# A change to a kernel

A Trainium2 kernel in raw Bass. Each change is traced through the code before it is run; then its result is given, and at the end why.

## The inputs

The reference program's inputs, by name, type and shape:

~~~text
x: float32 [3125, 128]
src: int32 [100000]
dst: int32 [100000]
edge_attr_32: float32 [100000, 32]
edge_type_8: int32 [100000]
edge_weight: float32 [100000]
L0_gnn_weight: float32 [128, 128]
L0_gnn_bias: float32 [128]
L0_gnn_bn_gamma: float32 [128]
L0_gnn_bn_beta: float32 [128]
L1_gnn_weight: float32 [8, 128, 128]
L2_gnn_att: float32 [8, 32]
L3_gnn_Wq: float32 [128, 128]
L3_gnn_bq: float32 [128]
L3_gnn_Wk: float32 [128, 128]
L3_gnn_bk: float32 [128]
L3_gnn_Wv: float32 [128, 128]
L3_gnn_bv: float32 [128]
L3_gnn_We: float32 [32, 8]
L3_gnn_be: float32 [8]
L3_gnn_Wo: float32 [128, 128]
L3_gnn_bo: float32 [128]
~~~

## The kernel

This version passes the check below. Parts that the changes do not touch are left out, as marked.

~~~python
import concourse.bass as bass
from concourse import mybir
from contextlib import ExitStack
F32 = mybir.dt.float32
BF16 = mybir.dt.bfloat16
I32 = mybir.dt.int32
ALU = mybir.AluOpType
ACT = mybir.ActivationFunctionType
AXX = mybir.AxisListType.X
ENG = mybir.EngineType
P = 128
N = 3125
F = 128
E = 100000
EF = 32
NREL = 8
HEADS = 8
HD = F // HEADS
# ... lines 19 to 25 stand in the diff
NKEY = 64
PADKEY = NKEY * NKEY - 1
BODY = 16
QUAD = 4
HALF = 8
T = -(-(E // P + 1 + NB) // BODY) * BODY
# ... lines 32 to 37 left out
ATT = 16
ATT_BUFS = 5
ATT_STEPS = 2 * ATT_BUFS
ATT_ROUNDS = EC // ATT // ATT_STEPS
GROUPS = P * EC // P
# ... lines 43 to 50 left out
QUADS = SPAN // QUAD
DEEP = 4
ENDS = 6
# ... lines 54 to 60 stand in the diff
    ctx = ExitStack()
    with ctx:
        def sb(name, shape, dt=F32):
            return ctx.enter_context(nc.sbuf_tensor(name, shape, dt))
        def sem(name):
            return ctx.enter_context(nc.semaphore(name))
        def dram(name, shape, dt=F32):
            return nc.dram_tensor(name, shape, dt, kind="Internal").ap()
        rec = dram("rec", [P * EC, REC])
        rec2 = dram("rec2", [P * EC, REC])
# ... lines 71 to 76 left out
        work = sb("work", [P, T * REC])
        scores = sb("scores", [P, T * HEADS])
        flags = sb("flags", [P, CE + 2], BF16)
        X = sb("X", [P, NB, F])
# ... lines 81 to 86 left out
        maps = sb("maps", [P, T], I32)
        end_maps = sb("end_maps", [P, 2 * NH], I32)
        idx_a = sb("idx_a", [P, T + BODY], I32)
        idx_b = sb("idx_b", [P, T + BODY], I32)
        idx_ring = sb("idx_ring", [P, SPAN], I32)
        ident_w = sb("ident_w", [P, P + 2 * HEADS])
        node_no_i = sb("node_no_i", [P, 1], I32)
        node_no = sb("node_no", [P, 1])
        ones = sb("ones", [P, P])
        lower = sb("lower", [P, P])
        iota = sb("iota", [P, P])
        iota_i = sb("iota_i", [P, P], I32)
        thr = sb("thr", [P, NKEY])
        head_mask = sb("head_mask", [P, HEADS])
        att_col = sb("att_col", [P, 2])
# ... lines 102 to 109 stand in the diff
        wqkv = sb("wqkv", [P, 3, F])
        wo = sb("wo", [P, F])
        vecs = sb("vecs", [P, 7, F])
        hT = sb("hT", [P, 2, F])
        col = sb("col", [P, 8, NB])
        cum = sb("cum", [P, 2, 28])
        tot = sb("tot", [P, NKEY])
        totc = sb("totc", [P, NKEY])
        base = sb("base", [P, NKEY])
        below = sb("below", [NBX, 4])
        rounded = sb("rounded", [NBX, 3], I32)
        rounded_f = sb("rounded_f", [NBX, 3])
        n_tiles = sb("n_tiles", [NBX, 2])
        first_tile = sb("first_tile", [NBX, 2])
        end_tile = sb("end_tile", [NBX, 2])
        shift = sb("shift", [NBX, 1])
        bounds = sb("bounds", [NBX, 3])
        diag = sb("diag", [NBX, 3, NBX])
# ... lines 128 to 133 left out
        vio = sb("vio", [P, 4])
# ... lines 135 to 140 left out
        psA = ctx.enter_context(nc.psum_tensor("psA", [P, HALF, 256], F32))
        psT = ctx.enter_context(nc.psum_tensor("psT", [P, 2, QUAD, P], F32))
        psG = ctx.enter_context(nc.psum_tensor("psG", [P, 2, QUAD, P], F32))
        onehot_t = onehot[:, 2, :, :].rearrange("p (a b) c -> p a b c", b=QUAD)
        recs = work[:, 0:EC * REC].rearrange("p (c w) -> p c w", w=REC)
# ... lines 146 to 149 left out
        sc_t = scores[:, :].rearrange("p (t h) -> p t h", h=HEADS)
# ... lines 151 to 179 left out
        dst_i = scores[:, 0:EC].bitcast(I32)
        src_i = scores[:, EC:2 * EC].bitcast(I32)
        typ_i = scores[:, 2 * EC:3 * EC].bitcast(I32)
        w_in = scores[:, 3 * EC:4 * EC]
        key = scores[:, 4 * EC:5 * EC]
        hit = scores[:, 5 * EC:6 * EC]
        cnt = scores[:, 6 * EC:7 * EC]
        key_i = scores[:, 7 * EC:8 * EC].bitcast(I32)
# ... lines 188 to 196 stand in the diff
        sort_rec = acc[:, :, :].rearrange("p b f -> p (b f)")[:, EC:EC + HALF * REC].rearrange(
            "p (c w) -> p c w", w=REC)
        dst_id = acc[:, :, :].rearrange("p b f -> p (b f)")[:, 0:T]
# ... lines 200 to 203 left out
        tile_no_i = tile_no.bitcast(I32)
        place_t = acc[:, :, :].rearrange("p b f -> p (b f)")[:, 3 * T:4 * T].bitcast(I32)
        place_t2 = idx_a[:, 0:T]
        def bc(ap, n):
            return ap.rearrange("p (k o) -> p k o", o=1).to_broadcast([ap.shape[0], ap.shape[1], n])
        def rep(ap, n):
            return ap.rearrange("p (o k) -> p o k", o=1).to_broadcast([ap.shape[0], n, ap.shape[1]])
        def blocks_of(engine, row, first, n):
            _, regs = nc.values_load_multi_w_load_instructions(
                maps[row:row + 1, bass.ds(first, n)], engines=[engine], min_val=0, max_val=NB,
                skip_runtime_bounds_check_because="the tile map points to blocks 0 to NB")
# ... lines 215 to 222 stand in the diff
        iota_set = sem("iota_set")
        dve_consts = sem("dve_consts")
        attr_in = [sem(f"attr_in{i}") for i in range(ATT_BUFS)]
# ... lines 226 to 245 left out
        gap_out = sem("gap_out")
        tail_out = sem("tail_out")
# ... lines 248 to 255 stand in the diff
        slot = [sem(f"slot{i}") for i in range(BODY)]
        quad_out = [sem(f"quad_out{i}") for i in range(QUADS)]
# ... lines 258 to 281 left out
        h_t = sem("h_t")
# ... lines 283 to 355 left out
        def span_sum(h, t, n):
            return {8: psA[:, 4 * (h % 2), :], 4: psA[:, 4 * (h % 2) + 2 * (t // 4 % 2), :],
                    2: psT[:, t // 2 % 2, :, :].rearrange("p a b -> p (a b)"),
                    1: psG[:, t % 2, :, :].rearrange("p a b -> p (a b)")}[n]
        def field_out(copy, engine, i):
            engine.wait_ge(group_t, i + 1)
            k = min(P, T - (i // 4) * P)
            ts = slice((i // 4) * P, (i // 4) * P + k)
# ... lines 364 to 368 left out
            else:
                h = 4 * (i % 4 - 2)
                ins = copy(sc_t[:, ts, h:h + 4].rearrange("p t h -> p h t"), ps)
            ins.then_inc(field_copy[i % 2], 1)
        def pout(b):
# ... lines 374 to 386 stand in the diff
            with sp.Fori(0, EC // ATT // ATT_BUFS - 1) as g:
                for i in range(ATT_BUFS):
                    sp.wait_ge(attr_t, g * ATT_BUFS + (i + 1))
                    sp.dma_start(attr[0:EP, i, :, :],
                                 attr_d[:, bass.ds(g * (ATT_BUFS * ATT) + (i + ATT_BUFS) * ATT, ATT), :])\
                        .then_inc(attr_in[i], 16)
            sp.wait_ge(recs_set, 1)
            sp.dma_start(rec.rearrange("(p c) w -> p (c w)", c=EC), work[:, 0:EC * REC]).then_inc(rec_out, 16)
# ... lines 395 to 397 left out
            with sp.If(unsorted):
                sp.wait_ge(so_pass, 1)
                sp.dma_start(work[:, 0:EC * REC], rec2.rearrange("(p c) w -> p (c w)", c=EC)).then_inc(so_in, 16)
# ... lines 401 to 407 stand in the diff
                sp.dma_start(msg_seq[:, h, :, :].rearrange("p s w -> p (s w)"),
                             msgs_p[:, bass.ds(first * MSG, HALF * MSG)]).then_inc(msg_in[h], 16)
# ... lines 410 to 412 left out
            with sp.Fori(0, ROUNDS - 1) as g:
# ... lines 414 to 421 left out
            def write_back(n, rows):
                g0 = at_slot[f"{n}a"]
                with sp.Fori(0, BODIES) as g:
                    for k in range(4):
                        for j in range(QUAD):
                            sp.wait_ge(slot[4 * k + j], g * 16 + (g0 + 16))
                        sp.dma_start(rows_seq[:, bass.ds(g * (BODY * F) + 4 * k * F, QUAD * F)]
                                     .rearrange("p (s w) -> p s w", w=F), rows(k)).then_inc(wb[k], 16)
# ... lines 430 to 461 left out
            sp.dma_start(out[(NB - 1) * P:N, :], X[0:NLAST, NB - 1, :]).then_inc(out_done, 16)
            sp.wait_ge(out_done, 32)
        @block.gpsimd
        def _(pool):
            def weigh(n):
                pool.wait_ge(ring_free, n - 1)
                with pool.Fori(0, ROUNDS) as g:
                    for h in range(RING):
# ... lines 470 to 473 left out
                        nc.gpsimd.tensor_tensor(
                            wgt_ring[:, h, :, 0:F].rearrange("p s (h d) -> p s h d", d=HD),
                            seq_ring[:, h, :, :].rearrange("p s (h d) -> p s h d", d=HD),
                            ex.rearrange("p s (h o) -> p s h o", o=1).to_broadcast([P, HALF, HEADS, HD]),
                            ALU.mult).then_inc(wgt_rdy, 1)
# ... lines 479 to 481 left out
            nc.gpsimd.iota(iota_i[:], pattern=[[1, P]], base=0, channel_multiplier=0).then_inc(iota_set, 1)
            nc.gpsimd.iota(node_no_i[:], pattern=[[1, 1]], base=0, channel_multiplier=1).then_inc(iota_set, 1)
            nc.gpsimd.iota(tile_no_i, pattern=[[1, T]], base=0, channel_multiplier=0).then_inc(iota_set, 1)
            pool.wait_ge(iota_set, 6)
            nc.gpsimd.affine_select(out=ident_w[:], in_=ident_w[:], compare_op=ALU.not_equal, fill=1.0,
                                    base=HEADS, pattern=[[-1, P + 2 * HEADS]], channel_multiplier=1)\
                .then_inc(iota_set, 1)
            nc.gpsimd.affine_select(out=lower[:], in_=lower[:], compare_op=ALU.is_gt, fill=0.0, base=0,
                                    pattern=[[1, P]], channel_multiplier=-1).then_inc(iota_set, 1)
            nc.gpsimd.affine_select(out=head_mask[:], in_=head_mask[:], compare_op=ALU.is_ge, fill=0.0, base=0,
                                    pattern=[[-HD, HEADS]], channel_multiplier=1).then_inc(iota_set, 1)
            pool.wait_ge(iota_set, 9)
            nc.gpsimd.affine_select(out=head_mask[:], in_=head_mask[:], compare_op=ALU.is_ge, fill=0.0,
# ... lines 495 to 515 stand in the diff
                nc.gpsimd.indirect_dma_start(
                    msgs, bass.IndirectOffsetOnAxis(ap=gap_i[:, 0, b:b + 1], axis=0),
                    bn[:, :, :].rearrange("p a f -> p (a f)")[:, 0:MSG], None,
# ... lines 519 to 521 left out
            with pool.If(unsorted):
                pool.wait_ge(rec_out, 16)
                for n, target in enumerate((rec2, rec)):
                    pool.wait_ge(so_place, n + 1)
                    c0, s0 = n * 2 * (EC // HALF), n * 16 * HALF * (EC // HALF)
                    with pool.Fori(0, EC // HALF) as g:
                        nc.gpsimd.tensor_copy(sort_rec, recs[:, bass.ds(g * HALF, HALF), :]).then_inc(so_copy, 1)
                        nc.gpsimd.tensor_copy(idx_ring[:, 0:HALF], place_i[:, bass.ds(g * HALF, HALF)])\
# ... lines 530 to 576 left out
            for n, ph, table, ring in ((2, "2a", gat_table, gat_ring), (3, "3a", kv_table, kv_ring)):
# ... lines 578 to 581 left out
                with pool.Fori(0, BODIES) as g:
# ... lines 583 to 588 left out
                                ring[:, s, :], None, table,
                                bass.IndirectOffsetOnAxis(ap=idx_ring[:, s:s + 1], axis=0)).then_inc(slot[s], 16)
                if n > 1:
# ... lines 592 to 621 stand in the diff
                    nc.scalar.activation(H2[:, nodes_part(i), :], H[:, nodes_part(i), :], ACT.Square)\
                        .then_inc(squared, 1)
            def std(n):
# ... lines 625 to 627 left out
            def transpose_out(n, b):
                act.wait_ge(h_t, n * NB + b + 1)
                nc.scalar.activation(hT[:, b % 2, :], psT[:, b % 2, 0, :], ACT.Copy).then_inc(h_t_sb, 1)
            def onehots_out(ph, g, k):
                act.wait_ge(tr_done, g * 4 + (at_turn[ph] + k + 1))
                nc.scalar.activation(onehot_t[:, k % 2, :, :], psT[:, k % 2, :, :], ACT.Copy).then_inc(oht_rdy, 1)
            def indices(idx, first, s):
                nc.scalar.activation(idx_ring[:, s:s + QUAD], idx[:, bass.ds(first, QUAD)], ACT.Copy)\
                    .then_inc(idx_rdy, 1)
            def feed_deep():
                for k in range(QUADS):
                    indices(idx_b, 4 * k, 4 * k)
                with act.Fori(0, ROUNDS - 1) as g:
# ... lines 641 to 658 left out
            def exps_behind(n):
                act.wait_ge(ring_free, n - 1)
                with act.Fori(0, ROUNDS) as g:
                    for h in range(RING):
                        act.wait_ge(agg, g * SPAN + (at_agg[f"{n}b"] + (h + 1 - RING) * HALF))
                        nc.scalar.activation(wgt_ring[:, h, :, F:F + HEADS],
# ... lines 665 to 670 stand in the diff
                    transpose_out(0, b + 1)
                act.wait_ge(h_mm, b + 1)
                nc.scalar.activation(nodes[:, b, :], pout(b)[:, 0:F], ACT.Copy).then_inc(h_out, 1)
            act.wait_ge(work_zero, 1)
            def attr_out(g, i):
                act.wait_ge(attr_t, g * ATT_STEPS + (i + 1))
                if not isinstance(g, int) or i >= 2:
                    act.wait_ge(attr_mm, g * ATT_STEPS + (i - 1))
                nc.scalar.activation(onehot_t[:, i % 2, :, 0:EP], psT[:, i % 2, :, 0:EP], ACT.Copy)\
# ... lines 680 to 687 stand in the diff
            biases_out(ATT_ROUNDS - 1, ATT_STEPS - 1)
            for i in range(1, 4 * TC, 2):
                field_out(nc.scalar.copy, act, i)
            with act.Fori(0, BODIES) as g:
                for k in range(DEEP):
                    act.wait_ge(tr_done, g * DEEP + (k + 1))
                    nc.scalar.activation(onehot_tq[:, k, :, :], ps_turn[k], ACT.Copy).then_inc(oht_rdy, 1)
# ... lines 695 to 699 left out
            for b in range(NB):
# ... lines 701 to 705 left out
                nc.scalar.activation(rel_stage[:, b % 2, 0:512], pout(b)[:, 0:512], ACT.Copy)\
# ... lines 707 to 723 left out
        def _(pe):
            def node_products(n, weights):
                pe.wait_ge(h_rdy, n + 1)
                nc.tensor.transpose(psT[:, 0, 0, :], H[:, 0, :], ident).then_inc(h_t, 1)
                for b in range(NB):
                    if b + 1 < NB:
                        nc.tensor.transpose(psT[:, (b + 1) % 2, 0, :], H[:, b + 1, :], ident).then_inc(h_t, 1)
# ... lines 731 to 782 left out
            def weighted_sums(n):
                with pe.Fori(0, ROUNDS) as g:
# ... lines 785 to 791 left out
            def carries(d):
                pe.wait_ge(edge_in, 2 * d + 3)
                nc.tensor.matmul(psG[0:1, 0, 0, :], MAXS[:, CE - 1:CE] if d % 2 == 0 else MAXS[:, 0:1], ident,
                                 start=True, stop=True).then_inc(edge_mm, 1)
                pe.wait_ge(edge_in, 2 * d + 4)
                sh = 0 if d % 2 == 0 else 2 * HEADS
                nc.tensor.matmul(psG[:, 1, 0, 0:1], carried[0:1, sh:sh + P], ones[0:1, 0:1],
# ... lines 799 to 805 stand in the diff
                for j in range(QUAD):
                    ins = nc.tensor.transpose(
                        psT[:, i % 2, j, 0:EP],
                        attr[0:EP, i % ATT_BUFS, 4 * j:4 * j + 4, :].rearrange("p c f -> p (c f)"),
                        ident[0:EP, 0:EP])
# ... lines 811 to 823 stand in the diff
            for m in range(2):
                for i in range(2):
                    nc.tensor.matmul(base_ps[0:NBX, 2, 2 * m + i:2 * m + i + 1], cum[:, m, i:i + NBX],
                                     ones[:, 0:1], start=True, stop=True)
            nc.tensor.matmul(base_ps[:, 1, 0:2], ones[:], vio[:, 2:4], start=True, stop=True).then_inc(base_mm, 1)
            pe.wait_ge(map_col, 1)
            nc.tensor.matmul(base_ps[0:NBX, 2, 0:2], lower[0:NBX, 0:NBX], n_tiles[:], start=True, stop=True)\
# ... lines 831 to 833 left out
            nc.tensor.matmul(base_ps[:, 0, 0:NB], ones[0:NBX, :], diag[:, 0, 0:NB], start=False, stop=True)
            nc.tensor.matmul(base_ps[:, 1, 0:2 * NBX], ones[0:NBX, :],
                             diag[:, 1:3, :].rearrange("p a b -> p (a b)"), start=True, stop=True).then_inc(base_mm, 1)
            attr_rounds(pe, 2, ATT_ROUNDS, attr_transposes, bias_products)
            bias_products(ATT_ROUNDS - 1, ATT_STEPS - 1)
# ... lines 839 to 861 left out
            for i in range(4 * TC):
# ... lines 863 to 867 left out
                rows = group_rows[c].rearrange("p (e w) -> p e w", w=REC)
# ... lines 869 to 884 left out
            with pe.Fori(0, BODIES) as g:
                regs = blocks_of(ENG.PE, 0, g * BODY, BODY)
                for k in range(DEEP):
                    turn(g * DEEP + (k + 2), k + 2)
                    pe.wait_ge(oht_rdy, g * DEEP + (k + 1))
                    for j in range(QUAD):
                        ins = nc.tensor.matmul(ps_got[k][:, j, :], onehot_tq[:, k, j, :],
                                               nodes[:, bass.ds(regs[QUAD * k + j], 1), :], start=True, stop=True)
                    ins.then_inc(got, 1)
            pe.wait_ge(edge_in, 2)
            nc.tensor.matmul(psG[0:1, 0, 0, :], chunk_ends[:, 2:3], ident, start=True, stop=True)
            nc.tensor.matmul(psG[0:1, 0, 1, :], chunk_ends[:, 3:4], ident, start=True, stop=True).then_inc(edge_mm, 1)
            with pe.Fori(0, ROUNDS) as g:
# ... lines 898 to 902 left out
            for i, src in enumerate((H, H2)):
                if i == 0:
                    pe.wait_ge(bn_in, 1)
                for b in range(NB):
                    if i == 1 and b in (0, nodes_part(1).start):
                        pe.wait_ge(squared, squares_at["bn"] + (1 if b == 0 else 2))
                    k = NLAST if b == NB - 1 else P
# ... lines 910 to 915 stand in the diff
                    pe.wait_ge(oh_rdy, g * QUADS + (at_oh["1"] + k + 1))
                    pe.wait_ge(quad_in[k], g * (16 * QUAD) + 16 * QUAD)
# ... lines 918 to 923 left out
            fetch("2a", lambda r: s_dst[:, bass.ds(r, 1), :], HEADS)
# ... lines 925 to 929 left out
            node_products(3, [wqkv[:, :, :]])
            fetch("3a", lambda r: nodes[:, bass.ds(r, 1), :], F)
# ... lines 932 to 938 left out
        def _(dve):
            V = nc.vector
            sc = scores[:, :].rearrange("p (c j h) -> p c j h", c=CH, h=HEADS)
            def drain():
                dve.drain()
            def one_hots(first, k):
                V.tensor_tensor(onehot[:, k % 2, 0:QUAD, :], rep(iota[:, :], QUAD),
                                bc(dst_local[:, bass.ds(first, QUAD)], P), ALU.is_equal).then_inc(oh_rdy, 1)
            def one_hots_deep(first, k):
                V.tensor_tensor(onehot_q[:, k % DEEP, :, :], rep(iota[:, :], QUAD),
                                bc(dst_local[:, bass.ds(first, QUAD)], P), ALU.is_equal).then_inc(oh_rdy, 1)
# ... lines 950 to 970 left out
            def layernorm(n):
# ... lines 972 to 983 left out
                V.tensor_scalar(col[:, 3, :], col[:, 2, :], 1.0 / F, LN_EPS, ALU.mult, ALU.add).then_inc(ln_var, 1)
# ... lines 985 to 987 left out
                V.scalar_tensor_tensor(H, H, 0.0, bc(col[:, 5, :], F), ALU.max, ALU.mult).then_inc(h_rdy, 1)
# ... lines 989 to 1026 left out
            def weighted(n):
                ph = f"{n}b"
                def prepare(g, h):
                    b, first = h % AHEAD, g * SPAN + h * HALF
                    V.tensor_tensor(onehot[:, b, :, :], rep(iota[:, :], HALF),
                                    bc(dst_local[:, bass.ds(first, HALF)], P), ALU.is_equal).then_inc(oh_rdy, 1)
                dve.wait_ge(oh_rdy, at_oh[ph])
                block_sums(ph, 0, F + HEADS, prepare)
            def shares(eps_op):
# ... lines 1036 to 1039 left out
                drain()
                V.tensor_tensor(H.rearrange("p b (h d) -> p b h d", d=HD),
                                acc[:, 0:NB, 0:F].rearrange("p b (h d) -> p b h d", d=HD),
# ... lines 1043 to 1054 stand in the diff
            V.memset(zeros, 0.0)
            V.memset(place, 0.0)
            V.memset(vio[:], 0.0)
# ... lines 1058 to 1061 left out
            V.tensor_copy(iota[:], iota_i[:])
            V.tensor_copy(map_rhs, tile_no_i)
            drain()
# ... lines 1065 to 1093 stand in the diff
            V.tensor_copy(key, key_i).then_inc(counts_set, 1)
            dve.wait_ge(base_mm, 1)
            V.tensor_scalar(flag[:, 0:1], base_ps[:, 1, 0:1], 0.5, None, ALU.is_gt)
            V.tensor_copy(below[:], base_ps[0:NBX, 2, 0:4])
# ... lines 1098 to 1125 left out
            V.scalar_tensor_tensor(end_tile[:], ident[0:NBX, NB:NB + 1].to_broadcast([NBX, 2]), 1e6, end_tile[:],
                                   ALU.mult, ALU.add).then_inc(map_col, 1)
# ... lines 1128 to 1140 left out
            V.scalar_tensor_tensor(gap[:, 0, :], gap[:, 2, :], float(T), gap[:, 3, :], ALU.mult, ALU.add)
            drain()
            V.scalar_tensor_tensor(gap[:, 0, :], gap[:, 0, :], -float(PLACES), gap[:, 1, :], ALU.add, ALU.mult)
            drain()
            V.tensor_scalar(gap_i[:, 0, :], gap[:, 0, :], float(PLACES), None, ALU.add).then_inc(gap_set, 1)
            def places(n):
                with dve.Fori(0, n) as b:
                    V.tensor_scalar(hit, key, iota[:, bass.ds(b, 1)], None, ALU.is_equal)
                    drain()
                    V.tensor_tensor_scan(cnt, hit, zeros, base[:, bass.ds(b, 1)], ALU.add, ALU.add)
                    drain()
                    V.tensor_tensor(cnt, cnt, hit, ALU.mult)
                    drain()
                    V.tensor_tensor(place, place, cnt, ALU.add)
# ... lines 1155 to 1182 stand in the diff
            with dve.If(unsorted):
                dve.wait_ge(rec_out, 16)
                for n in range(2):
                    if n:
                        dve.wait_ge(so_in, 16)
                    V.tensor_copy(dst_i, recs[:, :, D_])
                    V.memset(place, 0.0)
                    drain()
                    if n:
                        V.tensor_scalar(key_i, dst_i, 6, None, ALU.arith_shift_right)
                    else:
                        V.tensor_scalar(key_i, dst_i, NKEY - 1, None, ALU.bitwise_and)
                    drain()
                    V.tensor_copy(key, key_i)
                    drain()
                    with dve.Fori(0, NKEY) as b:
                        V.tensor_scalar(hit, key, iota[:, bass.ds(b, 1)], 0.0, ALU.is_equal, ALU.add,
                                        accum_out=tot[:, bass.ds(b, 1)])
                        drain()
                    V.tensor_tensor_scan(totc[:], tot[:], zeros[:, 0:NKEY], 0.0, ALU.add, ALU.add)
# ... lines 1203 to 1205 left out
                    V.tensor_scalar(base[:], psG[:, 1, 0, 0:NKEY], -1.0, None, ALU.add)
                    drain()
                    places(NKEY)
                    V.tensor_copy(place_i, place).then_inc(so_place, 1)
# ... lines 1210 to 1215 stand in the diff
            for m in range(2):
                V.tensor_scalar(map_tmp[0:NBX, :], tile_no[0:NBX, :], first_tile[:, m:m + 1], None, ALU.is_ge)
                V.tensor_scalar(map_tmp2[0:NBX, :], tile_no[0:NBX, :], end_tile[:, m:m + 1], None, ALU.is_lt)
                drain()
                V.tensor_tensor(map_tmp[0:NBX, :], map_tmp[0:NBX, :], map_tmp2[0:NBX, :], ALU.mult)
                drain()
                V.tensor_scalar(map_rhs[0:NBX, :], map_tmp[0:NBX, :], node_no[0:NBX, :], None, ALU.mult)\
                    .then_inc(map_col, 1)
                dve.wait_ge(map_mm, 2 + m)
                if m == 0:
                    for c in range(TC):
                        k = min(P, T - c * P)
                        V.scalar_tensor_tensor(group_f[0:k, c:c + 1], node_no[0:k, :], float(c * P),
                                               psG[0:k, 1, 3, c:c + 1], ALU.add, ALU.add)
# ... lines 1230 to 1233 left out
                    V.tensor_copy(vio[:, 1:2], zeros[:, 0:1]).then_inc(map_set, 1)
# ... lines 1235 to 1270 left out
            V.tensor_scalar(idx_a[:, 0:T], fields[:, 0, :], float(PLACES), None, ALU.add).then_inc(tiles_set, 1)
            V.tensor_copy(by_chunk, dst_id.rearrange("p (c j o) -> p c j o", c=CH, o=1)
                          .to_broadcast([P, CH, CT, HEADS])).then_inc(mv_rdy, 1)
# ... lines 1274 to 1278 left out
            V.tensor_tensor(flags[:, 0:1], chunk_ends[:, 0:1], psG[:, 0, 0, 0:1], ALU.not_equal)
            V.tensor_tensor(flags[:, CE:CE + 1], chunk_ends[:, 1:2], psG[:, 0, 0, 1:2], ALU.not_equal)
# ... lines 1281 to 1283 left out
            def messages(g):
                for k in range(QUADS):
# ... lines 1286 to 1289 left out
                    V.tensor_tensor(msg_ring[:, 4 * k:4 * k + 4, 0:F], ps_got[k % DEEP],
                                    bc(weight[:, bass.ds(g * SPAN + 4 * k, QUAD)], F), ALU.mult)
                    V.tensor_copy(msg_ring[:, 4 * k:4 * k + 4, F], src_f[:, bass.ds(g * SPAN + 4 * k, QUAD)])
                    V.tensor_copy(idx_ring[:, 4 * k:4 * k + 4], idx_a[:, bass.ds(g * SPAN + 4 * k, QUAD)])\
                        .then_inc(quad_rdy, 1)
# ... lines 1295 to 1300 stand in the diff
            V.tensor_reduce(chunk_ends[:, 2:3], flags[:, 0:CE], AXX, ALU.min)
            V.tensor_reduce(chunk_ends[:, 3:4], flags[:, 1:CE + 1], AXX, ALU.min).then_inc(edge_in, 1)
            dve.wait_ge(edge_mm, 2)
            V.tensor_copy(link[0:1, :, :], psG[0:1, 0, 0:2, :])
# ... lines 1305 to 1307 left out
            def prepare(g, h):
                b, first = h % AHEAD, g * SPAN + h * HALF
                dve.wait_ge(msg_in[h % RING], g * 16 + 16 * (h // RING + 1))
                V.tensor_tensor(src_local[:, b * HALF:(b + 1) * HALF], msg_seq[:, h % RING, :, F],
                                block_lo[:, bass.ds(first, HALF)], ALU.subtract).then_inc(src_sub, 1)
                dve.wait_ge(src_sub, g * RING + (h + 1))
                V.tensor_tensor(onehot[:, b, :, :], rep(iota[:, :], HALF),
                                bc(src_local[:, b * HALF:(b + 1) * HALF], P), ALU.is_equal).then_inc(oh_rdy, 1)
            dve.wait_ge(oh_rdy, at_oh["0b"])
            block_sums("0b", 32, F, prepare)
            V.tensor_tensor(H, acc[:, 0:NB, 0:F], rep(vecs[:, 0, :], NB), ALU.add).then_inc(bn_in, 1)
# ... lines 1319 to 1326 left out
            V.tensor_scalar(bn[:, 1, :], psG[:, 0, 0, :], 1.0 / N, LN_EPS, ALU.mult, ALU.add).then_inc(bn_var, 1)
# ... lines 1328 to 1356 left out
            V.tensor_tensor(X[:, :, :], X[:, :, :], acc[:, 0:NB, 0:F], ALU.add).then_inc(acc_used, 1)
# ... lines 1358 to 1365 left out
            with dve.Fori(0, BODIES) as g:
                for k in range(4):
# ... lines 1368 to 1377 left out
                    V.scalar_tensor_tensor(sc_t[:, bass.ds(g * BODY + 4 * k, QUAD), :], sums, 0.2, sums,
                                           ALU.mult, ALU.max).then_inc(quad_rdy, 1)
# ... lines 1380 to 1389 left out
            V.tensor_copy(carry[:, 0:1], ones[:, 0:1]).then_inc(ring_free, 1)
# ... lines 1391 to 1406 left out
            with dve.Fori(0, BODIES) as g:
                for k in range(4):
# ... lines 1409 to 1415 left out
                    V.tensor_tensor(prod.rearrange("p (s w) -> p s w", w=F), psG[:, k % 2, :, :],
                                    kv_ring[:, 4 * k:4 * k + 4, 0:F], ALU.mult).then_inc(prod_rdy, 1)
# ... lines 1418 to 1422 left out
                    V.scalar_tensor_tensor(scores[:, at], raw, float(HD) ** -0.5, MAXS[:, at],
                                           ALU.mult, ALU.add).then_inc(quad_rdy, 1)
# ... lines 1425 to 1434 left out
            V.tensor_copy(carry[:, 0:1], ones[:, 0:1]).then_inc(ring_free, 1)
# ... lines 1436 to 1438 left out
            V.tensor_tensor(X[:, :, :], X[:, :, :], rep(vecs[:, 6, :], NB), ALU.add).then_inc(h_rdy, 1)
# ... lines 1440 to 1458 left out
~~~

## The check

Each version is built for the chip and then run in the instruction-level simulator with its race detector on. The run must end, and the outputs must be finite and agree with the reference within bounds. A version can fail by a data race, a semaphore race, a deadlock, NaN or inf, wrong values, a read of memory that it has not written, or a refusal by the build. The simulator fills memory that was never written with NaN and refuses most reads of bytes that still belong to an earlier tile. The race detector takes semaphore waits and drains, with what follows from them, as order. Queue order serves between TensorE's matmuls and transposes, except in the row-tile case below; on another engine it does not order a compute instruction's write after an earlier compute instruction's read, whatever the distance. It also counts as data races, when nothing orders them, two engines on one PSUM bank and 32-partition quadrant, reads included; two matmuls from different row tiles of one tiling mode into one bank and quadrant; and two Pool instructions in which different Q7 cores both read or both write the same 16 partitions, the cores being counted from each operand's start partition. A wait on an engine's compute instruction covers its earlier compute instructions. Most reads of SBUF or PSUM bytes last written under another tensor's name are refused, padding included.

## Change 1, to the kernel above

~~~diff
--- before.py
+++ after.py
@@ -19,7 +19,9 @@
 NB = -(-N // P)
 NBX = NB + 1
 NLAST = N - (NB - 1) * P
+NLAST16 = 48
 EP = 125
+EP16 = 112
 EC = E // EP
 REC = 16
 D_, S_, T_, W_, POS_, EE_ = 0, 1, 2, 3, 4, 8
@@ -54,7 +56,8 @@
 AHEAD = 3
 ROUNDS = T // SPAN
 MG = -(-CT // QUAD)
-N_CONSTS = 6 + 7 + 2 * QUAD + 2 * HEADS
+N_FIRST = 1 + QUAD
+N_CONSTS = 5 + 7 + 1 + 2 * HEADS
 assert EP * EC == E and T % CH == 0 and EC % (2 * ATT * ATT_BUFS) == 0 and NB % 2 == 1 and T * REC * 4 <= 56 * 1024
 assert CE * CH == T * P and 2 * CE <= T * REC and ROUNDS * SPAN == T and RING % 2 == RING % AHEAD == 0
 def gnn(nc, a, out):
@@ -102,8 +105,7 @@
         att_blk = sb("att_blk", [P, 2 * HEADS])
         s_dst = sb("s_dst", [P, NBX, HEADS])
         we_blk = sb("we_blk", [P, QUAD * HEADS])
-        be_row = sb("be_row", [1, QUAD * HEADS])
-        be_step = sb("be_step", [1, ATT * HEADS])
+        be = sb("be", [P, HEADS])
         attr = sb("attr", [P, ATT_BUFS, ATT, EF])
         w0 = sb("w0", [P, F])
         w_rel = sb("w_rel", [P, NREL, F])
@@ -188,9 +190,9 @@
         zeros = onehot[:, :, :, :].rearrange("p a b c -> p (a b c)")[:, 0:EC]
         place = onehot[:, :, :, :].rearrange("p a b c -> p (a b c)")[:, EC:2 * EC]
         flat_acc = acc[:, :, :].rearrange("p b f -> p (b f)")
-        hits = hit, key_i.bitcast(F32)
-        ranks = cnt, flat_acc[:, T:T + EC]
-        picked = flat_acc[:, 0:EC], flat_acc[:, 3 * T:3 * T + EC]
+        hits = hit, key_i.bitcast(F32), flat_acc[:, 0:EC]
+        ranks = [psA[:, 4 * i:4 * i + 4, :].rearrange("p a b -> p (a b)")[:, 0:EC] for i in range(2)]
+        unused = [hits[0], hits[1], flat_acc[:, 0:EC], flat_acc[:, 3 * T:3 * T + EC]]
         base_ps = psA[:, 2:4, :].rearrange("p a (b c) -> p (a b) c", c=P)
         ident = ident_w[:, HEADS:HEADS + P]
         place_i = acc[:, :, :].rearrange("p b f -> p (b f)")[:, 0:EC].bitcast(I32)
@@ -215,8 +217,11 @@
             return regs
         pads_set = sem("pads_set")
         edges_in = sem("edges_in")
+        first_in = sem("first_in")
         consts_in = sem("consts_in")
         x_in = sem("x_in")
+        nxt_in = sem("nxt_in")
+        rest_in = sem("rest_in")
         row_zero = sem("row_zero")
         work_zero = sem("work_zero")
         work_free = sem("work_free")
@@ -248,8 +253,7 @@
         group_in = [sem(f"group_in{i}") for i in range(TC)]
         group_t = sem("group_t")
         field_copy = [sem(f"field_copy{i}") for i in range(2)]
-        picked_set = sem("picked_set")
-        place_add = sem("place_add")
+        be_add = sem("be_add")
         bias_out = sem("bias_out")
         bias_in = sem("bias_in")
         tiles_set = sem("tiles_set")
@@ -374,13 +378,18 @@
             return psA[:, 4 * (b % 2):4 * (b % 2) + 4, :].rearrange("p a b -> p (a b)")
         @block.sync
         def _(sp):
+            def edge_rows(dst, name, done):
+                for rows in (slice(0, EP16), slice(EP16, EP)):
+                    sp.dma_start(dst[rows, :], a[name].rearrange("(p c) -> p c", c=EC)[rows, :]).then_inc(done, 16)
             sp.wait_ge(pads_set, 1)
-            for dst, name in ((dst_i, "dst"), (src_i, "src"), (typ_i, "edge_type_8")):
-                sp.dma_start(dst[0:EP, :], a[name].rearrange("(p c) -> p c", c=EC)).then_inc(edges_in, 16)
-            sp.dma_start(w_in[0:EP, :], a["edge_weight"].rearrange("(p c) -> p c", c=EC)).then_inc(edges_in, 16)
+            edge_rows(dst_i, "dst", edges_in)
+            edge_rows(src_i, "src", edges_in)
+            sp.wait_ge(pads_set, 3)
             with nc.allow_non_contiguous_dma("one element of each partition's successor"):
                 sp.dma_start(nxt[0:EP - 1, 0:1], a["dst"].rearrange("(p c) -> p c", c=EC)[1:EP, 0:1])\
-                    .then_inc(edges_in, 16)
+                    .then_inc(nxt_in, 16)
+            edge_rows(typ_i, "edge_type_8", rest_in)
+            edge_rows(w_in, "edge_weight", rest_in)
             attr_d = a["edge_attr_32"].rearrange("(p c) f -> p c f", c=EC)
             for i in range(ATT_BUFS):
                 sp.dma_start(attr[0:EP, i, :, :], attr_d[:, i * ATT:(i + 1) * ATT, :]).then_inc(attr_in[i], 16)
@@ -401,7 +410,7 @@
                 sp.wait_ge(so_pass, 2)
             with sp.Else():
                 sp.nop()
-            sp.wait_ge(tiles_set, 1)
+            sp.wait_ge(be_add, 1)
             sp.dma_start(bias_seq, scores[:, :]).then_inc(bias_out, 16)
             msgs_p = msgs.rearrange("(p t) w -> p (t w)", t=T)
             def load_half(first, h):
@@ -495,21 +504,13 @@
                                     base=HD - 1, pattern=[[HD, HEADS]], channel_multiplier=-1)\
                 .then_inc(iota_set, 1)
             nc.gpsimd.memset(bn[:, :, :], 0.0).then_inc(row_zero, 1)
+            pool.wait_ge(work_free, 1)
+            pool.wait_ge(h_t, NB)
+            nc.gpsimd.memset(recs[:, :, POS_ + 1:REC], 0.0).then_inc(work_zero, 1)
             pool.wait_ge(row_zero, 1)
+            pool.wait_ge(x_in, 48)
             pool.dma_start(msgs.rearrange("(p t) w -> p t w", t=T)[:, MG_T:T, :],
                            rep(bn[:, :, :].rearrange("p a f -> p (a f)")[:, 0:MSG], T - MG_T)).then_inc(tail_out, 16)
-            pool.wait_ge(work_free, 1)
-            pool.wait_ge(h_t, NB)
-            nc.gpsimd.memset(recs[:, :, POS_ + 1:EE_], 0.0).then_inc(work_zero, 1)
-            def add_picked(b, i):
-                pool.wait_ge(picked_set, b + 1)
-                if not (isinstance(b, int) and b == 0):
-                    pool.wait_ge(place_add, b)
-                nc.gpsimd.tensor_tensor(place, place, picked[i], ALU.add).then_inc(place_add, 1)
-            add_picked(0, 0)
-            with pool.Fori(0, NB // 2) as g:
-                for i in range(2):
-                    add_picked(g * 2 + (i + 1), 1 - i)
             pool.wait_ge(tail_out, 16)
             pool.wait_ge(gap_set, 1)
             for b in range(NB):
@@ -592,30 +593,30 @@
                     weigh(n)
         @block.scalar
         def _(act):
-            loads = []
-            def load(dst, src):
-                act.dma_start(dst, src).then_inc(consts_in, 16)
-                loads.append(dst)
             act.dma_start(X[:, 0:NB - 1, :], a["x"][0:(NB - 1) * P, :].rearrange("(b p) f -> p b f", p=P))\
                 .then_inc(x_in, 16)
             act.wait_ge(pads_set, 2)
-            act.dma_start(X[0:NLAST, NB - 1, :], a["x"][(NB - 1) * P:N, :]).then_inc(x_in, 16)
-            load(w0[:], a["L0_gnn_weight"])
-            load(w_rel[:], a["L1_gnn_weight"].rearrange("r i o -> i r o"))
-            for i, n in enumerate(("Wq", "Wk", "Wv")):
-                load(wqkv[:, i, :], a["L3_gnn_" + n])
-            load(wo[:], a["L3_gnn_Wo"])
-            for i, n in enumerate(("L0_gnn_bias", "L0_gnn_bn_gamma", "L0_gnn_bn_beta",
-                                   "L3_gnn_bq", "L3_gnn_bk", "L3_gnn_bv", "L3_gnn_bo")):
-                load(vecs[:, i, :], a[n].rearrange("(o n) -> o n", o=1).to_broadcast([P, F]))
+            for rows in (slice(0, NLAST16), slice(NLAST16, NLAST)):
+                act.dma_start(X[rows, NB - 1, :], a["x"][(NB - 1) * P:N, :][rows, :]).then_inc(x_in, 16)
+            act.dma_start(w0[:], a["L0_gnn_weight"]).then_inc(first_in, 16)
             for i in range(QUAD):
-                load(be_row[0:1, HEADS * i:HEADS * (i + 1)], a["L3_gnn_be"].rearrange("(o n) -> o n", o=1))
-                load(we_blk[EF * i:EF * (i + 1), HEADS * i:HEADS * (i + 1)], a["L3_gnn_We"])
-            for h in range(HEADS):
-                for i in range(2):
-                    load(att_col[HD * h:HD * (h + 1), i:i + 1],
-                         a["L2_gnn_att"][h, HD * i:HD * (i + 1)].rearrange("(n o) -> n o", o=1))
-            assert len(loads) == N_CONSTS
+                act.dma_start(we_blk[EF * i:EF * (i + 1), HEADS * i:HEADS * (i + 1)], a["L3_gnn_We"])\
+                    .then_inc(first_in, 16)
+            def load(dst, src):
+                act.dma_start(dst, src).then_inc(consts_in, 16)
+            def load_consts():
+                load(w_rel[:], a["L1_gnn_weight"].rearrange("r i o -> i r o"))
+                for i, n in enumerate(("Wq", "Wk", "Wv")):
+                    load(wqkv[:, i, :], a["L3_gnn_" + n])
+                load(wo[:], a["L3_gnn_Wo"])
+                for i, n in enumerate(("L0_gnn_bias", "L0_gnn_bn_gamma", "L0_gnn_bn_beta",
+                                       "L3_gnn_bq", "L3_gnn_bk", "L3_gnn_bv", "L3_gnn_bo")):
+                    load(vecs[:, i, :], a[n].rearrange("(o n) -> o n", o=1).to_broadcast([P, F]))
+                load(be[:], a["L3_gnn_be"].rearrange("(o n) -> o n", o=1).to_broadcast([P, HEADS]))
+                for h in range(HEADS):
+                    for i in range(2):
+                        load(att_col[HD * h:HD * (h + 1), i:i + 1],
+                             a["L2_gnn_att"][h, HD * i:HD * (i + 1)].rearrange("(n o) -> n o", o=1))
             def squares(at):
                 for i in range(2):
                     act.wait_ge(centred, at + i + 1)
@@ -665,6 +666,7 @@
                                              sc_t[:, bass.ds(g * SPAN + h * HALF, HALF), :], ACT.Copy)\
                             .then_inc(ex_rdy, 1)
             std(1)
+            load_consts()
             transpose_out(0, 0)
             for b in range(NB):
                 if b + 1 < NB:
@@ -680,8 +682,8 @@
                     .then_inc(attr_t_sb, 1)
             def biases_out(g, i):
                 act.wait_ge(attr_mm, g * ATT_STEPS + (i + 1))
-                nc.scalar.activation(recs[:, bass.ds(g * (ATT_STEPS * ATT) + i * ATT, ATT), EE_:EE_ + HEADS],
-                                     psG[:, i % 2, 0, :].rearrange("p (c h) -> p c h", h=HEADS), ACT.Copy)\
+                nc.scalar.activation(recs[0:EP, bass.ds(g * (ATT_STEPS * ATT) + i * ATT, ATT), EE_:EE_ + HEADS],
+                                     psG[0:EP, i % 2, 0, :].rearrange("p (c h) -> p c h", h=HEADS), ACT.Copy)\
                     .then_inc(bias_put, 1)
             attr_rounds(act, 0, 1, attr_out, biases_out)
             attr_rounds(act, 1, ATT_ROUNDS, attr_out, biases_out)
@@ -799,7 +801,7 @@
                                  start=True, stop=True).then_inc(edge_mm, 1)
             pe.wait_ge(iota_set, 10)
             pe.wait_ge(dve_consts, 1)
-            pe.wait_ge(consts_in, 16 * N_CONSTS)
+            pe.wait_ge(first_in, 16 * N_FIRST)
             node_products(0, [w0[:]])
             def attr_transposes(g, i):
                 pe.wait_ge(attr_in[i % ATT_BUFS], g * 32 + 16 * (1 + i // ATT_BUFS))
@@ -811,13 +813,11 @@
                 ins.then_inc(attr_t, 1)
             def bias_products(g, i):
                 pe.wait_ge(attr_t_sb, g * ATT_STEPS + (i + 1))
-                nc.tensor.matmul(psG[:, i % 2, 0, :], ones[0:1, :], be_step[0:1, :], start=True, stop=False)
                 for j in range(QUAD):
                     k = QUAD * HEADS
                     ins = nc.tensor.matmul(psG[0:EP, i % 2, 0, k * j:k * (j + 1)], onehot_t[:, i % 2, j, 0:EP],
-                                           we_blk[:], start=False, stop=(j == QUAD - 1))
+                                           we_blk[:], start=True, stop=True)
                 ins.then_inc(attr_mm, 1)
-            pe.wait_ge(dve_consts, 2)
             attr_rounds(pe, 0, 1, attr_transposes, bias_products)
             attr_rounds(pe, 1, 2, attr_transposes, bias_products)
             pe.wait_ge(counts_set, 1)
@@ -910,6 +910,7 @@
                     ins = nc.tensor.matmul(psG[:, 0, 0, :], ones[0:k, :], src[0:k, b, :],
                                            start=(b == 0), stop=(b == NB - 1))
                 ins.then_inc(bn_mm, 1)
+            pe.wait_ge(consts_in, 16 * N_CONSTS)
             node_products(1, [w_rel[:, 0:4, :], w_rel[:, 4:8, :]])
             with pe.Fori(0, ROUNDS) as g:
                 for k in range(QUADS):
@@ -1043,12 +1044,12 @@
                                 den.rearrange("p b (h o) -> p b h o", o=1).to_broadcast([P, NB, HEADS, HD]), ALU.mult)\
                     .then_inc(acc_used, 1)
             V.memset(dst_i, PADKEY)
-            V.memset(src_i, PADKEY)
+            V.memset(src_i, PADKEY).then_inc(pads_set, 1)
+            V.memset(X[:, NB - 1, :], 0.0)
+            V.memset(we_blk[:], 0.0).then_inc(pads_set, 1)
             V.memset(typ_i, 0)
             V.memset(nxt[:], PADKEY)
             V.memset(w_in, 0.0).then_inc(pads_set, 1)
-            V.memset(X[:, NB - 1, :], 0.0)
-            V.memset(we_blk[:], 0.0).then_inc(pads_set, 1)
             V.memset(ones[:], 1.0)
             V.memset(nodes[:, NB, :], 0.0)
             V.memset(s_dst[:, NB, :], 0.0)
@@ -1065,29 +1066,28 @@
             V.tensor_copy(tile_no, map_rhs)
             V.tensor_scalar(thr[:], iota[:, 0:NKEY], float(P), None, ALU.mult)
             V.tensor_copy(node_no[:], node_no_i[:]).then_inc(dve_consts, 1)
-            dve.wait_ge(x_in, 32)
+            dve.wait_ge(x_in, 48)
             layernorm(1)
             drain()
             V.tensor_tensor(X[:, :, :], X[:, :, :], H, ALU.add).then_inc(work_free, 1)
-            dve.wait_ge(consts_in, 16 * N_CONSTS)
-            V.tensor_copy(be_step[0:1, :].rearrange("o (n k) -> o n k", n=QUAD), rep(be_row[0:1, :], QUAD))\
-                .then_inc(dve_consts, 1)
-            dve.wait_ge(edges_in, 5 * 16)
+            dve.wait_ge(edges_in, 4 * 16)
+            dve.wait_ge(nxt_in, 16)
             V.tensor_tensor(hit[:, 0:EC - 1], dst_i[:, 0:EC - 1], dst_i[:, 1:EC], ALU.is_gt)
             V.tensor_tensor(vio[:, 1:2], dst_i[:, EC - 1:EC], nxt[:, 0:1], ALU.is_gt)
             drain()
             V.tensor_reduce(vio[:, 0:1], hit[:, 0:EC - 1], AXX, ALU.add)
-            drain()
-            V.tensor_tensor(vio[:, 2:3], vio[:, 0:1], vio[:, 1:2], ALU.add)
             V.tensor_copy(key, dst_i)
             V.tensor_copy(cnt, src_i)
             drain()
-            with dve.Fori(0, NBX + 1) as b:
-                V.tensor_scalar(hit, key, thr[:, bass.ds(b, 1)], 0.0, ALU.is_lt, ALU.add,
-                                accum_out=cum[:, 0, bass.ds(b, 1)])
-                V.tensor_scalar(key_i.bitcast(F32), cnt, thr[:, bass.ds(b, 1)], 0.0, ALU.is_lt, ALU.add,
-                                accum_out=cum[:, 1, bass.ds(b, 1)])
-                drain()
+            V.tensor_tensor(vio[:, 2:3], vio[:, 0:1], vio[:, 1:2], ALU.add)
+            for b in range(NBX + 1):
+                V.tensor_scalar(unused[b % 2], key, thr[:, b:b + 1], 0.0, ALU.is_lt, ALU.add,
+                                accum_out=cum[:, 0, b:b + 1])
+                V.tensor_scalar(unused[2 + b % 2], cnt, thr[:, b:b + 1], 0.0, ALU.is_lt, ALU.add,
+                                accum_out=cum[:, 1, b:b + 1])
+                if b % 2 == 1:
+                    drain()
+            drain()
             V.tensor_tensor(tot[:, 0:NB], cum[:, 1, 1:NB + 1], cum[:, 1, 0:NB], ALU.subtract)
             V.tensor_scalar(key_i, src_i, 7, None, ALU.arith_shift_right)
             drain()
@@ -1155,28 +1155,20 @@
                     drain()
             V.tensor_scalar(hits[0], key, iota[:, 0:1], None, ALU.is_equal)
             drain()
-            def rank(b, i):
-                V.tensor_tensor_scan(ranks[i], hits[i], zeros, base[:, bass.ds(b, 1)], ALU.add, ALU.add)
-                if not (isinstance(b, int) and b == 0):
-                    dve.wait_ge(picked_set, b)
-                V.tensor_scalar(hits[1 - i], key, iota[:, bass.ds(b + 1, 1)], None, ALU.is_equal)
+            for b in range(NB):
+                V.tensor_tensor_scan(ranks[b % 2], hits[b % 3], zeros, base[:, b:b + 1], ALU.add, ALU.add)
+                if b + 1 < NB:
+                    V.tensor_scalar(hits[(b + 1) % 3], key, iota[:, b + 1:b + 2], None, ALU.is_equal)
                 drain()
-                if not isinstance(b, int) or b >= 2:
-                    dve.wait_ge(place_add, b - 1)
-                V.tensor_tensor(picked[i], ranks[i], hits[i], ALU.mult).then_inc(picked_set, 1)
-            rank(0, 0)
-            rank(1, 1)
-            with dve.Fori(1, (NB - 1) // 2) as g:
-                for i in range(2):
-                    rank(g * 2 + i, i)
-            rank(NB - 1, 0)
+                V.copy_predicated(place, hits[b % 3].bitcast(I32), ranks[b % 2])
+            drain()
             dve.wait_ge(work_zero, 1)
             V.tensor_copy(recs[:, :, D_], dst_i)
             V.tensor_copy(recs[:, :, S_], src_i)
+            dve.wait_ge(rest_in, 4 * 16)
             V.tensor_copy(recs[:, :, T_], typ_i)
             V.tensor_copy(recs[:, :, W_], w_in)
             dve.wait_ge(bias_put, EC // ATT)
-            dve.wait_ge(place_add, NB)
             V.tensor_copy(recs[:, :, POS_], place).then_inc(recs_set, 1)
             V.tensor_copy(vio[:, 0:1], zeros[:, 0:1]).then_inc(flag_set, 1)
             unsorted = dve.value_load(flag[0:1, 0:1], min_val=0, max_val=1)
@@ -1210,6 +1202,7 @@
                 dve.wait_ge(so_pass, 2)
             with dve.Else():
                 dve.nop()
+            dve.wait_ge(consts_in, 16 * N_CONSTS)
             V.tensor_scalar(att_blk[:, 0:HEADS], head_mask[:], att_col[:, 0:1], None, ALU.mult)
             V.tensor_scalar(att_blk[:, HEADS:2 * HEADS], head_mask[:], att_col[:, 1:2], None, ALU.mult)
             drain()
@@ -1295,6 +1288,7 @@
             messages(0)
             with dve.Fori(1, ROUNDS) as g:
                 messages(g)
+            V.tensor_tensor(sc_t, sc_t, rep(be[:], T), ALU.add).then_inc(be_add, 1)
             drain()
             V.tensor_scalar(flags[:, 0:CE + 1], flags[:, 0:CE + 1], -BIG, None, ALU.mult)
             drain()
~~~

### Trace

1. The hunks in order.
- Constants: `NLAST16 = 48`, `EP16 = 112`, `N_FIRST = 5`, `N_CONSTS = 29`.
- `be [P, HEADS]` replaces `be_row` and `be_step`.
- `hits` gains `flat_acc[:, 0:EC]`; `ranks` moves to `psA[:, 0:4]` and `psA[:, 4:8]`; `unused` is new.
- Semaphores added: `first_in`, `nxt_in`, `rest_in`, `be_add`. Removed: `picked_set`, `place_add`.
- SP: edge loads split at row 112; `bias_seq` store waits on `be_add`.
- Pool: memset of `recs` widened to `POS_ + 1:REC` and moved up; `add_picked` removed; wait on `x_in` 48.
- ACT: last block of `x` split; constants deferred into `load_consts()`; `biases_out` limited to `0:EP`.
- PE: waits on `first_in`; bias matmul removed, each product `start=True, stop=True`; `consts_in` wait moved before `node_products(1, ...)`.
- DVE: memsets reordered; counting loop and rank loop unrolled; `copy_predicated`; `be` added to `sc_t`.

2. Counts. NB = 25, NLAST = 53, EC = 800, T: 781 + 1 + 25 = 807, rounded to 816. `edges_in`: 2 × 2 DMAs = 64, waited as `4 * 16`. `rest_in`: 64, waited as 64. `x_in`: 1 + 2 DMAs = 48. `first_in`: 1 + 4 = 5, so 80. `load_consts`: 1 + 3 + 1 + 7 + 1 + 16 = 29, equal to 5 + 7 + 1 + 16. Each wait names the full total, so no partial count can meet it.

3. `pads_set`. Increment 1 follows `dst_i` and `src_i`, 2 follows `X[:, NB - 1, :]` and `we_blk`, 3 follows `typ_i`, `nxt`, `w_in`. SP waits 1 before `dst`/`src` and 3 before `nxt`, types and weights. ACT waits 2 before the last `x` block and `we_blk`. All three increments come from VectorE, and a wait covers earlier instructions. Each load follows its own memset.

4. Deferred constants. PE's first products read only `w0` and `we_blk`, both under `first_in`. `w_rel`, `wqkv`, `wo` come after `pe.wait_ge(consts_in, 16 * N_CONSTS)`. DVE reads `att_col`, `be` and `vecs[:, 0, :]` after its moved wait. Can that wait hang? `load_consts()` follows `std(1)`, which serves `layernorm(1)`, and nothing on that path needs `consts_in`. The body of `layernorm` is mostly left out; its printed lines read `col` and `H` only.

5. Pool. The memset still stands behind `work_free` and `h_t >= NB`. Both ACT (`act.wait_ge(work_zero, 1)` ahead of `biases_out`) and DVE wait for it. Columns 8 to 15 of rows 125 to 127 were formerly written by ACT; the wider memset now writes them, so the store of `work[:, 0:EC * REC]` finds them written. The tail DMA keeps `pool.wait_ge(row_zero, 1)`.

6. `bias_products`. Four matmuls write columns 32j to 32j + 31 of `psG[0:EP, i % 2, 0, :]`, each with `start=True`. The Trainium skill, "PSUM — Partial Sum Buffer", states that such a matmul clears written-bits, not data; nothing accumulates here, so the four results stand. ACT reads exactly rows `0:EP`. The removed `pe.wait_ge(dve_consts, 2)` guarded only `be_step`.

7. Counting loop, b = 0 to 26. b = 0 writes `hit` and `flat_acc[:, 0:800]`; b = 1 writes `key_i` and `flat_acc[:, 2448:3248]`, then drains; b = 2 reuses the first pair after that drain; b = 26 is followed by the closing `drain()`. The reduce that reads `hit` and the copies into `key`, `cnt` are separated from the loop by one drain. `vio[:, 2:3]` is written before `counts_set` rises on the same engine. Both `acc` ranges are those of the old `picked`. No buffer is written twice without a drain between.

8. Rank loop, order on VectorE. Write S for the scan, H for the compare, D for drain, C for `copy_predicated`.
- b = 0: S0 reads `hits[0]`, writes `ranks[0]`; H writes `hits[1]`; D; C0 reads `hits[0]`, `ranks[0]`, writes `place`.
- b = 1: S1 writes `ranks[1]`; H writes `hits[2]`; D; C1 reads `hits[1]`.
- b = 2: S2 writes `ranks[0]`, last read by C0; H writes `hits[0]`, last read by C0. The drain of b = 1 lies between.
- b = 13: S writes `ranks[1]`, H writes `hits[2]`; C12 beside them reads `ranks[0]`, `hits[0]`.
- b = 24: no H; C24 reads `hits[0]`, `ranks[0]`; `drain()` precedes the copy into `recs[:, :, POS_]`.
The neighbours of each C touch other buffers, and successive writes of `place` have a drain between. The old sum of rank × hit onto zero equals the predicated copy, since each edge hits one block; pads (key 31) keep 0.

9. Legality of `ranks`. 800 fp32 values are 3200 bytes, over banks 0–1 and 2–3. The writer is VectorE with a 4-byte dtype; the one-bank limit concerns matmul outputs. C has one PSUM input. Its SBUF operands start at partition 0. What the builder demands of `copy_predicated` the Trainium skill does not say beyond that.

10. Does another engine use `psA` during the loop? `base_ps = psA[:, 2:4, :]` is bank 1, bytes 2048 to 4095, which S0 overwrites up to byte 3200. `pout(b)` covers all four banks.
- `pout`: `node_products(0)` and ACT's copies into `nodes` precede `attr_out` on ACT. PE's `bias_products` waits on `attr_t_sb`, which covers those earlier copies. The `base_mm` matmuls follow two attribute rounds on PE, and DVE waits `base_mm` before the loop. That chain orders S0 after them.
- `base_ps` writes: the last printed one, `base_ps[:, 1, 0:2 * NBX]`, increments `base_mm`. `base` and `gap` appear to derive from these; the waits stand in lines left out. `gap_i` is finished before `hits[0]` and its `drain()`, which also orders VectorE's own earlier reads of `base_ps` before S0.
- Concurrent PE work is `attr_rounds(pe, 2, ...)`, on `psT` and `psG` only.
- Later: the printed map result is read from `psG[0:k, 1, 3, ...]` after `map_col` from DVE. PE lines 839 to 861 are left out. The printed lines show no PE or ACT access to `psA` inside the loop.

11. `be` added to `sc_t`. ACT and a second engine fill `sc_t` in `field_out`. The old store waited on `tiles_set`, which DVE increments, so DVE has the fields by then; the add comes later on DVE. The preceding `messages` touch `msg_ring`, `idx_ring`, `weight`, `src_f`. The store waits `be_add`, covering `tiles_set` too. Can the later store hang? `messages` feeds Pool's scatter and needs nothing printed from SP after that wait; SP's next loads, `load_half`, serve `block_sums("0b")`, which follows the add. Values: real edges get the same bias as before. Pad edges carry `be` too; they had it already through the removed matmul over all 128 rows. How pad edges are masked is left out.

12. Weighing. All counts agree and no printed line shows a fault. The riskiest new access is the scan into `psA` over `base_ps`; it is closed by the `base_mm` wait on DVE and the `drain()` after `hits[0]`. A bank conflict in omitted PE lines or a build refusal of the PSUM operands remains possible but unshown. The forecast is a pass.

Verdict before the run: it passes the check (chance of passing: 66 in 100).

### Result

The version passed the check. It also gave the right result on a Trainium2 chip.

## Why change 1 passed

A near version failed with a data race:

~~~text
RaceCondition: Single-core race (core 0)
WRITE(scores) without proper synchronization with prior op WRITE(scores) which is DVE instruction #38, but this WRITE is only synchronized with DVE instructions through #36.
Prior Instruction I-7900 : DVE TensorScalarPtr out=[dt.float32@scores_set+4000:[[6528, 128], [1, 800]], dt.float32@cum_set:[[56, 128], [1, 1]]] in=[dt.float32@scores_set+3200:[[6528, 128], [1, 800]], dt.float32@thr_set:[[64, 128], [1, 1]], 0] op0=AluOpType.is_lt reverse0=False op1=AluOpType.add reverse1=False apply_transpose=False is_tensor_scalar_addr=False is_scalar_tensor_tensor=False is_tensor_tensor_scan=False negate_second_output=False 
[cut]
~~~

From that version to this one:

~~~diff
--- before.py
+++ after.py
@@ -191,6 +191,7 @@
         place = onehot[:, :, :, :].rearrange("p a b c -> p (a b c)")[:, EC:2 * EC]
         flat_acc = acc[:, :, :].rearrange("p b f -> p (b f)")
-        hits = hit, key_i.bitcast(F32)
+        hits = hit, key_i.bitcast(F32), flat_acc[:, 0:EC]
         ranks = [psA[:, 4 * i:4 * i + 4, :].rearrange("p a b -> p (a b)")[:, 0:EC] for i in range(2)]
+        unused = [hits[0], hits[1], flat_acc[:, 0:EC], flat_acc[:, 3 * T:3 * T + EC]]
         base_ps = psA[:, 2:4, :].rearrange("p a (b c) -> p (a b) c", c=P)
         ident = ident_w[:, HEADS:HEADS + P]
@@ -1081,8 +1082,10 @@
             V.tensor_tensor(vio[:, 2:3], vio[:, 0:1], vio[:, 1:2], ALU.add)
             for b in range(NBX + 1):
-                V.tensor_scalar(hits[0], key, thr[:, b:b + 1], 0.0, ALU.is_lt, ALU.add,
+                V.tensor_scalar(unused[b % 2], key, thr[:, b:b + 1], 0.0, ALU.is_lt, ALU.add,
                                 accum_out=cum[:, 0, b:b + 1])
-                V.tensor_scalar(hits[1], cnt, thr[:, b:b + 1], 0.0, ALU.is_lt, ALU.add,
+                V.tensor_scalar(unused[2 + b % 2], cnt, thr[:, b:b + 1], 0.0, ALU.is_lt, ALU.add,
                                 accum_out=cum[:, 1, b:b + 1])
+                if b % 2 == 1:
+                    drain()
             drain()
             V.tensor_tensor(tot[:, 0:NB], cum[:, 1, 1:NB + 1], cum[:, 1, 0:NB], ALU.subtract)
@@ -1154,9 +1157,9 @@
             drain()
             for b in range(NB):
-                V.tensor_tensor_scan(ranks[b % 2], hits[b % 2], zeros, base[:, b:b + 1], ALU.add, ALU.add)
+                V.tensor_tensor_scan(ranks[b % 2], hits[b % 3], zeros, base[:, b:b + 1], ALU.add, ALU.add)
                 if b + 1 < NB:
-                    V.tensor_scalar(hits[1 - b % 2], key, iota[:, b + 1:b + 2], None, ALU.is_equal)
+                    V.tensor_scalar(hits[(b + 1) % 3], key, iota[:, b + 1:b + 2], None, ALU.is_equal)
                 drain()
-                V.copy_predicated(place, hits[b % 2].bitcast(I32), ranks[b % 2])
+                V.copy_predicated(place, hits[b % 3].bitcast(I32), ranks[b % 2])
             drain()
             dve.wait_ge(work_zero, 1)
~~~

The weakest place is the unrolled counting loop on VectorE. Each `tensor_scalar` is wanted only for `accum_out`, but it still writes its 800-element main output.

In the near version every trip wrote `hits[0]` and `hits[1]`, with no `drain()` inside the loop. The message names a prior write of `scores_set+4000`, which is `hit` (5 × 800), by an `is_lt` instruction reading `key` at `scores_set+3200`. The later write is cut from the message; it is likely the next trip's compare into `hits[0]`. The rule comes from the message: a write on DVE must be synchronized with an earlier DVE write of the same bytes, and here queue order was not accepted. The original kernel drained on every trip.

The passing version alternates `unused[b % 2]` and `unused[2 + b % 2]` over four separate ranges, and `if b % 2 == 1: drain()` stands before any reuse. b = 26 is closed by the final `drain()`.

The rank loop had a second hazard (not run). With two buffers, the compare of trip b + 1 overwrote the mask that trip b's `copy_predicated` had just read, with no drain between. `% 3` moves that write past the next drain.

The Trainium skill, "VectorE: DVE Perf Modes", reports stale same-engine reads after writes; it does not say whether this write-after-write harms a chip run.

The trace in hindsight. Steps 7 and 8 decided it: both checked each buffer reuse against a drain, which is what the near version lacked.

In step 10, "bytes 2048 to 4095, which S0 overwrites up to byte 3200" counts from the start of `psA`, so 1152 bytes of `base_ps` are overwritten.

Steps 4, 10 and 11 rested on left-out lines, step 9 on unknown builder behaviour. The result settles them: the build accepted `copy_predicated` with a PSUM input, no `psA` conflict was reported, and the later add of `be` left the outputs within bounds.

To carry over. When a VectorE loop is unrolled and its per-trip `drain()` is thinned out, list every buffer each trip writes, including the discarded main output of an `accum_out` instruction. Check that a drain or wait lies between each write and the previous write or read of those bytes.
